# A change to a kernel

A Trainium2 kernel in Tile. Each change is traced through the code before it is run; then its result is given, and at the end why.

## The inputs

From the reference program:

~~~python
kernel_name = 'mk_flamingo_gated_d4_seqx_r8_c6f1cf'
~~~

The reference program's inputs, by name, type and shape:

~~~text
x: float32 [4, 256, 128]
ctx_1024: float32 [4, 256, 128]
mask_BxSxS2_bk0: bool [4, 256, 256]
g_xattn: float32 [4]
g_ffn: float32 [4]
L0_xattn_Wq: float32 [128, 128]
L0_xattn_Wk: float32 [128, 128]
L0_xattn_Wv: float32 [128, 128]
L0_xattn_Wo: float32 [128, 128]
L0_ffn_W_Q: float32 [128, 128]
L0_ffn_W_K: float32 [128, 128]
L0_ffn_W_O: float32 [128, 128]
L0_ffn_W_inv: float32 [128, 128]
L0_ffn_V_fwd: float32 [8, 128, 64]
L0_ffn_W_fwd: float32 [8, 128, 64]
L0_ffn_U_fwd: float32 [8, 128, 64]
L0_ffn_b_fwd: float32 [8, 128]
L0_ffn_V_inv: float32 [8, 128, 64]
L0_ffn_W_inv_exp: float32 [8, 128, 64]
L0_ffn_U_inv: float32 [8, 128, 64]
L0_ffn_b_inv: float32 [8, 128]
L0_ffn_router_w1: float32 [128, 128]
L0_ffn_router_b1: float32 [128]
L0_ffn_router_w2: float32 [8, 128]
L0_ffn_router_b2: float32 [8]
L0_ffn_alpha_bi: float32 []
L0_ffn_expert_bias: float32 [8]
L1_xattn_Wq: float32 [1024, 128]
L1_xattn_Wkv: float32 [2048, 128]
L1_xattn_Wo: float32 [128, 1024]
L1_xattn_nbias: float32 [1]
L1_ffn_centroids: float32 [8, 128]
L1_ffn_gamma: float32 [8, 128]
L1_ffn_beta: float32 [8, 128]
L1_ffn_W1: float32 [8, 512, 128]
L1_ffn_b1: float32 [8, 512]
L1_ffn_W2: float32 [8, 128, 512]
L1_ffn_b2: float32 [8, 128]
L2_ffn_kernel: float32 [128, 128]
L2_ffn_bias: float32 [128]
L2_ffn_a: float32 [128, 16]
L2_ffn_b: float32 [16, 128]
L3_xattn_ln_l_w: float32 [128]
L3_xattn_ln_l_b: float32 [128]
L3_xattn_ln_c_w: float32 [128]
L3_xattn_ln_c_b: float32 [128]
L3_xattn_Wq: float32 [128, 1024]
L3_xattn_Wkv: float32 [128, 2048]
L3_xattn_Wo: float32 [1024, 128]
L3_xattn_bo: float32 [128]
L3_ffn_gate_w: float32 [8, 128]
L3_ffn_gate_k: float32 [8, 128, 512]
L3_ffn_up_k: float32 [8, 128, 512]
L3_ffn_down_k: float32 [8, 512, 128]
L3_ffn_sh_gate: float32 [128, 256]
L3_ffn_sh_up: float32 [128, 256]
L3_ffn_sh_down: float32 [256, 128]
~~~

## The kernel

This version passes the check below. Parts that the changes do not touch are left out, as marked.

~~~python
import math
from contextlib import ExitStack
import numpy as np
import concourse.bass as bass
import concourse.tile as tile
from concourse import bass_isa, mybir
from concourse._compat import with_exitstack
from concourse.masks import make_identity
F32 = mybir.dt.float32
U8 = mybir.dt.uint8
I32 = mybir.dt.int32
AF = mybir.ActivationFunctionType
ALU = mybir.AluOpType
AX = mybir.AxisListType
P = 128
B, S, D = 4, 256, 128
T = S // P
G = 2
GT = G * T
GN = G * S
H = 16
E = 8
# ... lines 23 to 27 left out
def flamingo_kernel(ctx: ExitStack, tc: tile.TileContext, a: dict, out: bass.AP):
    nc = tc.nc
    const = ctx.enter_context(tc.tile_pool(name="const", bufs=1))
    wts = ctx.enter_context(tc.tile_pool(name="wts", bufs=1))
    work = ctx.enter_context(tc.tile_pool(name="work", bufs=2))
    small = ctx.enter_context(tc.tile_pool(name="small", bufs=4))
    dram = ctx.enter_context(tc.tile_pool(name="dram", bufs=2, space=bass.MemoryType.DRAM))
    psum = ctx.enter_context(tc.tile_pool(name="psum", bufs=2, space=bass.MemoryType.PSUM))
    def ps_mm(shape, name):
        return psum.tile(shape, F32, tag="mm", name=name, bufs=6)
    def ps_out(shape, name):
        return psum.tile(shape, F32, tag="po", name=name, bufs=2)
    def ps_pair(name):
        return [ps_mm([P, 512], f"{name}_{i}") for i in range(2)]
    def feat(name):
        return work.tile([P, GN], F32, tag="feat", name=name, bufs=8)
    def big(shape, name):
        return work.tile(shape, F32, tag="big", name=name, bufs=4)
    copies = [0]
    def evac(dst, src):
        copies[0] += 1
        if copies[0] % 2:
            nc.vector.tensor_copy(dst, src)
        else:
            nc.scalar.copy(dst, src)
# ... lines 53 to 57 left out
    def load(name, shape, src, tag=None):
# ... lines 59 to 67 left out
    def load_wide(i, src, down=False):
        t = wide0[:, i, :]
        if down:
            t = t.rearrange("p (c d) -> p c d", c=4)
            src = src.rearrange("(c p) d -> p c d", p=P)
        nc.sync.dma_start(out=t, in_=src)
        return t
    ctxT = load("ctxT", [P, B * S], a["ctxT"])
# ... lines 76 to 86 left out
    ):
# ... lines 88 to 90 left out
        f0b.append(load(bb, [E, D], a[bb]))
# ... lines 92 to 96 left out
    ctx_tm = load("ctx_tm", [P, B, T, D], a["ctx"].rearrange("b (t p) d -> p b t d", p=P))
    maskT = wts.tile([P, B, T, S], U8, name="maskT")
    nc.sync.dma_start(out=maskT, in_=a["maskT"].rearrange("b (t p) q -> p b t q", p=P))
    nb1 = load("nb1", [P, 1], a["L1x_nbias"].partition_broadcast(P))
    wq1 = load("wq1", [P, 1024], a["L1x_WqT"], tag="xwq")
    wkv1 = load("wkv1", [P, 2048], a["L1x_WkvT"], tag="xwkv")
    wo1 = load("wo1", [P, 8, D], a["L1x_WoT"].rearrange("(c p) d -> p c d", p=P), tag="xwo")
# ... lines 104 to 110 left out
    lnlw = load("lnlw", [P, 1], a["L3x_ln_l_w"])
    lnlb = load("lnlb", [P, 1], a["L3x_ln_l_b"])
    lncw = load("lncw", [P, 1], a["L3x_ln_c_w"])
    lncb = load("lncb", [P, 1], a["L3x_ln_c_b"])
    bo3 = load("bo3", [1, D], a["L3x_bo"])
    gwT = load("gwT", [P, E], a["L3f_gate_wT"])
    shg = load("shg", [P, 256], a["L3f_sh_gate"])
    shu = load("shu", [P, 256], a["L3f_sh_up"])
    shd = load("shd", [P, 2, D], a["L3f_sh_down"].rearrange("(c p) d -> p c d", p=P))
    ident = const.tile([P, P], F32, name="ident")
    make_identity(nc, ident)
    tri = const.tile([P, S], F32, name="tri")
    nc.gpsimd.memset(tri, 1.0)
    nc.gpsimd.affine_select(
        out=tri, in_=tri, pattern=[[1, S]], compare_op=ALU.is_ge, fill=0.0, base=0, channel_multiplier=-1
# ... lines 126 to 131 stand in the diff
        out=below, in_=below, pattern=[[1, E], [-1, E]], compare_op=ALU.is_gt, fill=0.0, base=0, channel_multiplier=0
    )
    nth = const.tile([1, 16, E], F32, name="nth")
    nc.gpsimd.iota(nth, pattern=[[1, 16], [0, E]], base=0, channel_multiplier=0, allow_small_or_imprecise_dtypes=True)
    zero = const.tile([P, D], F32, name="zero")
    nc.gpsimd.memset(zero, 0.0)
    nval = const.tile([P, T], F32, name="nval")
    nc.gpsimd.iota(nval, pattern=[[P, T]], base=1, channel_multiplier=1, allow_small_or_imprecise_dtypes=True)
    neghalf = const.tile([P, T], F32, name="neghalf")
    nc.gpsimd.memset(neghalf, -0.5)
    ones = const.tile([1, P], F32, name="ones")
    nc.gpsimd.memset(ones, 1.0)
    nmx = []
    for i in range(2):
# ... lines 146 to 152 stand in the diff
    nc.vector.tensor_tensor(row8, row8, ident.rearrange("p (j e) -> p j e", j=4), ALU.mult)
    nc.vector.tensor_reduce(ones8, row8.rearrange("p j e -> p (j e)"), AX.X, ALU.add)
    def values8(name):
# ... lines 156 to 165 stand in the diff
    rn = const.tile([P, T], F32, name="rn")
    nc.vector.reciprocal(rn, nval)
    gn0 = const.tile([P, T], F32, name="gn0")
    nc.vector.tensor_scalar(gn0, rn, tg[:, 4:5], None, ALU.mult)
    rbias0 = const.tile([P, E], F32, name="rbias0")
    nc.vector.tensor_tensor(rbias0, rb0, eb0, ALU.add)
    wmax = const.tile([P, 1], F32, name="wmax")
    nc.vector.tensor_reduce(wmax, wk2, AX.X, ALU.max, apply_absolute_value=True)
    wall = const.tile([P, 1], F32, name="wall")
    nc.gpsimd.partition_all_reduce(wall, wmax, P, bass_isa.ReduceOp.max)
    wscale = const.tile([P, 1], F32, name="wscale")
    nc.vector.tensor_scalar(wscale, wall, 1.0 / 7.0, None, ALU.mult)
    rscale = const.tile([P, 1], F32, name="rscale")
    nc.vector.reciprocal(rscale, wscale)
    wq2 = const.tile([P, D], F32, name="wq2")
    nc.vector.tensor_scalar(wq2, wk2, rscale, ROUND, ALU.mult, ALU.add)
    nc.vector.tensor_scalar(wq2, wq2, ROUND, 7.0, ALU.subtract, ALU.min)
    nc.vector.tensor_scalar(wq2, wq2, -8.0, wscale, ALU.max, ALU.mult)
    def layernorm(src, dst, name):
        st = small.tile([P, T, 6], F32, tag="bnst", name=f"st_{name}")
        mv = small.tile([P, T, 2], F32, tag="bnmv", name=f"mv_{name}")
        for t in range(T):
            nc.vector.bn_stats(st[:, t, :], src[:, t, :])
            nc.vector.bn_aggr(mv[:, t, :], st[:, t, :])
        ve = small.tile([P, T], F32, tag="bnve", name=f"ve_{name}")
        nc.gpsimd.tensor_scalar(ve, mv[:, :, 1], EPS, None, ALU.add)
        rs = small.tile([P, T], F32, tag="bnrs", name=f"rs_{name}")
        nc.gpsimd.tensor_tensor(rs, ve, neghalf, ALU.pow)
        for t in range(T):
            o, i = dst(t), src[:, t, :]
            if len(o.shape) > 2:
# ... lines 197 to 203 stand in the diff
        pt = ps_mm([P, S], f"pt_{name}")
        for t in range(T):
            nc.tensor.transpose(pt[:, t * P : (t + 1) * P], src[:, t, :], ident)
        evac(dst, pt)
    def project(w, src, name):
        pp = ps_mm([P, GN], f"pp_{name}")
        nc.tensor.matmul(pp, lhsT=w, rhs=src, start=True, stop=True)
        o = feat(name)
        evac(o, pp)
        return o
    def heads8(dst, product, engine, name):
        for cp in range(2):
            pt = ps_mm([P, 2, S], f"h8_{name}_{cp}")
            for ci in range(2):
                product(pt[:, ci, :], 2 * cp + ci)
            engine(dst[:, 2 * cp : 2 * cp + 2, :], pt)
    def turned_heads(src):
        def product(out, c):
            for t in range(T):
                nc.tensor.transpose(out[:, t * P : (t + 1) * P], src[:, t, c].rearrange("p j e -> p (j e)"), ident)
        return product
    def attention8(batches, start, finish, layer):
        rows = [slice(32 * j, 32 * j + 32) for j in range(4)]
        class Batch:
            def __init__(self, b):
                self.b, self.name = b, f"a{layer}_{b}"
                self.qp, self.kp, self.va = start(b)
                self.oT = [feat(f"oTp_{self.name}_{n}").rearrange("p (c q) -> p c q", c=2) for n in range(2)]
                self.qm = [feat(f"qm_{self.name}_{n}").rearrange("p (c q) -> p c q", c=2) for n in range(2)]
            def scores(self, c):
                self.sc = [ps_mm([P, T, S], f"sc_{self.name}_{c}_{j}") for j in range(4)]
                for qt in range(T):
                    for j, r in enumerate(rows):
                        nc.tensor.matmul(
                            self.sc[j][:, qt, :],
                            lhsT=self.qp[r, c, qt * P : (qt + 1) * P],
                            rhs=self.kp[r, c, :],
                            start=True,
                            stop=True,
                        )
# ... lines 244 to 246 left out
            def less_max(self, c):
                pm = ps_out([P, S], f"pm_{self.name}_{c}")
                for t in range(T):
                    nc.tensor.transpose(
                        pm[:, t * P : (t + 1) * P], nmx[c % 2][:, t].rearrange("p j e -> p (j e)"), ident
                    )
                nc.vector.tensor_tensor(self.qm[c // 2][:, c % 2, :], pm, self.qp[:, c, :], ALU.add)
            def weights(self, c):
                st = [ps_mm([P, T, S], f"st_{self.name}_{c}_{j}") for j in range(4)]
                for kt in range(T):
                    for j, r in enumerate(rows):
                        nc.tensor.matmul(
                            st[j][:, kt, :],
                            lhsT=self.kp[r, c, kt * P : (kt + 1) * P],
# ... lines 261 to 265 left out
                for n in range(2):
                    pw = work.tile([P, 2, T, S], F32, tag="pr", name=f"pw_{self.name}_{c}_{n}", bufs=4)
                    for i in range(2):
                        nc.scalar.activation(pw[:, i], st[2 * n + i], AF.Exp, scale=SCALE8)
                    out.append(pw)
                return out
            def values(self, c, pw):
                if c % 2 == 0:
                    self.po = ps_out([P, 2, S], f"po_{self.name}_{c}")
                for kt in range(T):
                    for j, r in enumerate(rows):
                        nc.tensor.matmul(
                            self.po[r, c % 2, :],
                            lhsT=self.va[:, kt, 4 * c + j, :],
                            rhs=pw[j // 2][:, j % 2, kt, :],
                            start=(kt == 0),
                            stop=(kt == T - 1),
                        )
# ... lines 284 to 290 stand in the diff
                    for c in range(4):
                        nc.tensor.transpose(
                            pf[:, 4 * c : 4 * c + 4, :].rearrange("p h e -> p (h e)"),
                            self.oT[c // 2][:, c % 2, t * P : (t + 1) * P],
                            ident,
                        )
                    nc.vector.reciprocal(rs[:, t, :], pf[:, :, 8])
                    nc.vector.tensor_tensor(
                        o[:, t], pf[:, :, 0:8], rs[:, t, :].unsqueeze(2).to_broadcast([P, H, 8]), ALU.mult
                    )
                return o.rearrange("p t h e -> p t (h e)")
        def after(a, c, pw):
            a.values(c, pw)
            if c == 3:
                finish(a.b, a.divided())
        a = Batch(batches[0])
        a.scores(0)
        a.maxima(0)
        behind, following = None, None
        for n in range(4 * len(batches)):
            c = n % 4
            if c == 2 and n // 4 + 1 < len(batches):
                following = Batch(batches[n // 4 + 1])
            ahead = a if c < 3 else following
            if ahead:
                ahead.scores((c + 1) % 4)
            a.less_max(c)
            if ahead:
                ahead.maxima((c + 1) % 4)
            pw = a.weights(c)
            if behind:
                after(*behind)
            behind = (a, c, pw)
            if c == 3:
# ... lines 325 to 422 stand in the diff
        nc.vector.tensor_tensor(o, o, idx8, ALU.mult)
        first = small.tile([P, GT], F32, tag="first", name=f"first_{name}")
        nc.vector.tensor_reduce(first, o, AX.X, ALU.min)
        nc.vector.tensor_tensor(o, idx8, first.unsqueeze(2).to_broadcast([P, GT, E]), ALU.is_equal)
        return o
    def softmax8(lg, n, name):
        m = small.tile([P, n], F32, tag="smm", name=f"smm_{name}")
        nc.vector.tensor_reduce(m, lg, AX.X, ALU.max)
        nc.vector.tensor_tensor(lg, lg, m.unsqueeze(2).to_broadcast([P, n, E]), ALU.subtract)
        nc.scalar.activation(lg, lg, AF.Exp)
        s = small.tile([P, n], F32, tag="sms", name=f"sms_{name}")
        nc.vector.tensor_reduce(s, lg, AX.X, ALU.add)
        nc.vector.reciprocal(s, s)
        nc.vector.tensor_tensor(lg, lg, s.unsqueeze(2).to_broadcast([P, n, E]), ALU.mult)
    def down(h, w, n, name):
        py = ps_out([P, GT, D], f"py_{name}")
# ... lines 439 to 447 left out
    for layer, k in ((1, 1), (3, 2)):
        for g in range(B // G):
            t = dram.tile([blocks(k) * BLOCK, D], F32, tag=f"rows{layer}", name=f"rows_f{layer}_{g}")
            nc.sync.dma_start(
                out=t.rearrange("(j p) d -> p j d", p=P), in_=zero.unsqueeze(1).to_broadcast([P, blocks(k), D])
            )
            slots_of[f"f{layer}_{g}"] = t
    class Routed:
        def __init__(self, hots, src, name):
# ... lines 457 to 487 left out
            base = small.tile([P, GT, E], F32, tag="base", name=f"base_{name}", bufs=2)
# ... lines 489 to 523 left out
        def run(self, weights, width, up):
# ... lines 525 to 528 left out
            def down(j, h, w):
# ... lines 530 to 532 left out
                nc.scalar.copy(self.ys[:, j, :], py)
                if j % 4 == 3 or j == n - 1:
                    nc.sync.dma_start(out=bv[:, j // 4 * 4 : j + 1, :], in_=self.ys[:, j // 4 * 4 : j + 1, :])
            behind = None
            for j in range(n):
                pt = ps_mm([P, P], f"pt_{name}_{j}")
                nc.tensor.transpose(pt, self.xs[:, j, :], ident)
                h, w = up(self, j, pt, f"{name}_{j}")
                if behind:
                    down(*behind)
                behind = (j, h, w)
            down(*behind)
            out = []
            for i, si in enumerate(self.slots):
                y = feat(f"yg_{name}_{i}").rearrange("p (t d) -> p t d", t=GT)
# ... lines 548 to 551 left out
                out.append(y)
            return out
    def start0(b):
        cb = ctxT[:, b * S : (b + 1) * S]
        qk = big([P, 2, 4, S], f"qk0_{b}")
        qp, kp = qk[:, 0], qk[:, 1]
        def key_heads(out, c):
            nc.tensor.matmul(out, lhsT=wk0[:, c, :], rhs=cb, start=True, stop=True)
        heads8(kp, key_heads, lambda o, i: nc.scalar.activation(o, i, AF.Identity, bias=ones8), f"kp0_{b}")
        va = values8(f"a0_{b}")
        pv = ps_mm([P, T, H, 8], f"pv0_{b}")
        for t in range(T):
            nc.tensor.matmul(
                pv[:, t].rearrange("p h e -> p (h e)"), lhsT=cb[:, t * P : (t + 1) * P], rhs=wv0, start=True, stop=True
# ... lines 566 to 579 stand in the diff
            nc.tensor.matmul(pf[:, t, :], lhsT=oT[:, t * P : (t + 1) * P], rhs=wo0, start=True, stop=True)
        nc.vector.scalar_tensor_tensor(x[b], pf, tg[:, 0:1], x[b], ALU.mult, ALU.add)
    for _ in attention8(range(B), start0, finish0, 0):
        pass
    for g in range(B // G):
        xT = feat(f"f0x_{g}")
        cT = feat(f"f0c_{g}")
        pc = ps_out([P, GN], f"f0pc_{g}")
        for i in range(G):
            xn = normed(x[G * g + i], f"x0f_{g}_{i}")
            transposed(xT[:, i * S : (i + 1) * S], xn, f"f0_{g}_{i}")
            nc.tensor.matmul(pc[:, i * S : (i + 1) * S], lhsT=xn[:, 0, :], rhs=tri, start=True, stop=False)
            nc.tensor.matmul(
                pc[:, i * S + P : (i + 1) * S], lhsT=xn[:, 1, :], rhs=tri[:, 0:P], start=False, stop=True
            )
        evac(cT, pc)
        q0 = project(f0["L0f_WQT"], xT, f"f0q_{g}")
        k0 = project(f0["L0f_WKT"], cT, f"f0k_{g}")
        qs = [q0, project(f0["L0f_WinvT"], q0, f"f0iq_{g}")]
        ks = [k0, project(f0["L0f_WinvT"], k0, f"f0ik_{g}")]
        plg = ps_out([P, 2, GT, E], f"f0lg_{g}")
        for br in range(2):
            ph = ps_mm([P, GN], f"f0ph_{g}_{br}")
            nc.tensor.matmul(ph, lhsT=f0["L0f_w1T"], rhs=qs[br], start=True, stop=True)
            hT = feat(f"f0h_{g}_{br}")
            nc.scalar.activation(hT, ph, AF.Gelu, bias=b1c0)
# ... lines 606 to 609 left out
        lg = small.tile([P, 2 * GT, E], F32, tag="lg", name=f"f0w_{g}")
# ... lines 611 to 619 left out
        for br in range(2):
# ... lines 621 to 630 left out
            wb = big([P, 4, GN], f"f0wb_{g}_{br}")
# ... lines 632 to 634 left out
            wB.append(wb)
        po = ps_out([P, GN], f"f0po_{g}")
        for br in range(2):
            nc.tensor.matmul(po, lhsT=f0b[br], rhs=wT[br], start=(br == 0), stop=False)
        def products(br, c):
            cs = slice(c * P, (c + 1) * P)
            pp = ps_pair(f"f0pp_{g}_{br}_{c}")
            nc.tensor.matmul(pp[0], lhsT=f0v[br][:, cs], rhs=qs[br], start=True, stop=True)
            nc.tensor.matmul(pp[1], lhsT=f0w[br][:, cs], rhs=ks[br], start=True, stop=True)
            pr = work.tile([P, 2, 512], F32, tag="pr", name=f"f0pr_{g}_{br}_{c}", bufs=4)
            nc.scalar.copy(pr[:, 0, :], pp[1])
            nc.vector.tensor_tensor(pr[:, 1, :], pp[0], pr[:, 0, :], ALU.mult)
            nc.gpsimd.tensor_tensor(pr[:, 0, :], wB[br][:, c, :], pr[:, 1, :], ALU.mult)
            return pr
        def summed(br, c, pr):
            nc.tensor.matmul(po, lhsT=f0u[br][:, c, :], rhs=pr[:, 0, :], start=False, stop=(br == 1 and c == 3))
        behind = []
        for br in range(2):
            for c in range(4):
                behind.append((br, c, products(br, c)))
                if len(behind) > 3:
                    summed(*behind.pop(0))
        for args in behind:
            summed(*args)
        oT = feat(f"f0o_{g}")
        evac(oT, po)
        pf = ps_mm([P, GT, D], f"f0pf_{g}")
        for t in range(GT):
            nc.tensor.matmul(pf[:, t, :], lhsT=oT[:, t * P : (t + 1) * P], rhs=f0["L0f_WOT"], start=True, stop=True)
# ... lines 664 to 670 stand in the diff
            pr = work.tile([P, 2, 512], F32, tag="pr", name=f"pr_{name}", bufs=4)
            for jj in range(2):
                nc.vector.scalar_tensor_tensor(pr[:, jj, :], sc[jj], 0.125, neg, ALU.mult, ALU.add)
# ... lines 674 to 686 stand in the diff
            f = normed(x[G * g + i], f"x1f_{g}_{i}", tag="fe")
            transposed(feT[:, i * S : (i + 1) * S], f, f"f1x_{g}_{i}")
            fe.append(f)
        ne = [normed(f, f"x1n_{g}_{i}", tag="ne") for i, f in enumerate(fe)]
        psc = ps_out([P, GT, E], f"f1sc_{g}")
        for t in range(GT):
            nc.tensor.matmul(psc[:, t, :], lhsT=feT[:, t * P : (t + 1) * P], rhs=centT, start=True, stop=True)
        sc = small.tile([P, GT, E], F32, tag="lg", name=f"f1s_{g}")
        nc.vector.tensor_copy(sc, psc)
        m = small.tile([P, GT], F32, tag="smm", name=f"f1m_{g}")
        nc.vector.tensor_reduce(m, sc, AX.X, ALU.max)
        hot = first_is_max(sc, m, f"f1_{g}")
        r = Routed([hot], lambda t: ne[t // T][:, t % T, :], f"f1_{g}")
        al = small.tile([P, GT], F32, tag="al", name=f"f1al_{g}")
        nc.scalar.activation(al, m, AF.Sigmoid)
        pw = ps_mm([E, GN], f"f1pw_{g}")
        for t in range(GT):
            nc.tensor.matmul(pw[:, t * P : (t + 1) * P], lhsT=hot[:, t, :], rhs=ident, start=True, stop=True)
        hotT = work.tile([E, GN], F32, tag="neg", name=f"f1hT_{g}")
        evac(hotT, pw)
        pb = ps_out([P, GT, D], f"f1pb_{g}")
        for t in range(GT):
            nc.tensor.matmul(pb[:, t, :], lhsT=hotT[:, t * P : (t + 1) * P], rhs=b2r, start=True, stop=True)
        acc = work.tile([P, GT, D], F32, tag="acc", name=f"f1acc_{g}")
# ... lines 711 to 720 stand in the diff
        e = r.expert(j, [mybir.EngineType.DVE])
        nc.vector.tensor_copy(st, we1[:, bass.ds(e, 1), 0:1030].rearrange("p o n -> p (o n)"))
        hT = work.tile([P, P], F32, tag="xT", name=f"xT_{name}")
        nc.vector.tensor_scalar(hT, pt, st[:, 1028:1029], st[:, 1029:1030], ALU.mult, ALU.add)
        pp = ps_mm([P, 4, P], f"ph_{name}")
        h = feat(f"h_{name}").rearrange("p (f q) -> p f q", f=4)
        for f in range(4):
            nc.tensor.matmul(
                pp[:, f, :], lhsT=st[:, f * P : (f + 1) * P], rhs=hT, start=True, stop=True
            )
        for f in range(4):
            ph, bf = pp[:, f, :], st[:, 1024 + f : 1025 + f]
            if f < 2:
                nc.scalar.activation(h[:, f, :], ph, AF.Relu, bias=bf)
            else:
                nc.vector.tensor_scalar(h[:, f, :], ph, bf, 0.0, ALU.add, ALU.max)
        return h, st[:, 512:1024]
    for g, (r, fe, al, acc) in enumerate(groups1):
        (y,) = r.run(we1, 1030, up1)
        nc.vector.tensor_tensor(acc, acc, y, ALU.add)
        for t in range(GT):
            ft = fe[t // T][:, t % T, :]
            xt = x[G * g + t // T][:, t % T, :]
            nc.vector.scalar_tensor_tensor(acc[:, t, :], acc[:, t, :], al[:, t : t + 1], ft, ALU.mult, ALU.add)
            nc.vector.scalar_tensor_tensor(xt, acc[:, t, :], tg[:, 5:6], xt, ALU.mult, ALU.add)
    we3 = expert_weights("we3", 1536, a["L3f_experts"])
    wq3 = load("wq3", [P, 1024], a["L3x_Wq"], tag="xwq")
    wkv3 = load("wkv3", [P, 2048], a["L3x_Wkv"], tag="xwkv")
    wo3 = load("wo3", [P, 8, D], a["L3x_Wo"].rearrange("(c p) d -> p c d", p=P), tag="xwo")
    def start2(b):
        xpad = big([P, 2, T, 4, 4, 32], f"xpad_{b}")
        nc.gpsimd.memset(xpad, 0.0)
        qk = big([P, 2, 4, S], f"qk2_{b}")
        qp, kp = qk[:, 0], qk[:, 1]
        for t in range(T):
            nc.gpsimd.tensor_copy(
                xpad[:, 1, t, :, :, 0:8], ctx_tm[:, b, t, :].rearrange("p (c j e) -> p c j e", c=4, j=4)
            )
        nc.gpsimd.memset(xpad[:, 1, :, :, :, 8:9], 1.0)
        heads8(kp, turned_heads(xpad[:, 1]), nc.scalar.copy, f"kp2_{b}")
        va = values8(f"a2_{b}")
        nc.gpsimd.tensor_copy(va[:, :, :, 0:8], ctx_tm[:, b].rearrange("p t (h e) -> p t h e", e=8))
        layernorm(x[b], lambda t: xpad[:, 0, t, :, :, 0:8], f"x2a_{b}")
        heads8(qp, turned_heads(xpad[:, 0]), nc.vector.tensor_copy, f"qp2_{b}")
        return qp, kp, va
# ... lines 766 to 772 stand in the diff
        z = work.tile([17, S], F32, tag="z", name=f"z_{b}", bufs=1)
        nc.gpsimd.memset(z, 1.0)
        evac(z[0:16, :], pz)
        pf = ps_mm([P, T, D], f"pf2_{b}")
        for t in range(T):
            ts = slice(t * P, (t + 1) * P)
            nc.tensor.matmul(pf[:, t, :], lhsT=xT[:, ts], rhs=wq2, start=True, stop=False)
            nc.tensor.matmul(pf[:, t, :], lhsT=z[:, ts], rhs=wb2, start=False, stop=True)
        nc.vector.scalar_tensor_tensor(x[b], pf, tg[:, 6:7], x[b], ALU.mult, ALU.add)
    for _ in attention8(range(B), start2, finish2, 2):
        pass
    def clipped_exp(sc, name):
        pr = work.tile([P, 2, 512], F32, tag="pr", name=f"pr_{name}", bufs=4)
        for jj in range(2):
# ... lines 787 to 807 stand in the diff
        nc.vector.tensor_tensor(dst, pp[1], sl, ALU.mult)
    def route3(g):
        xT = feat(f"f3x_{g}")
        xs = []
        for i in range(G):
            xn = normed(x[G * g + i], f"x3f_{g}_{i}", tag="ne")
            transposed(xT[:, i * S : (i + 1) * S], xn, f"f3_{g}_{i}")
            xs.append(xn)
        plg = ps_out([P, GT, E], f"f3lg_{g}")
        for t in range(GT):
            nc.tensor.matmul(plg[:, t, :], lhsT=xT[:, t * P : (t + 1) * P], rhs=gwT, start=True, stop=True)
        sc = small.tile([P, GT, E], F32, tag="lg", name=f"f3s_{g}")
        nc.vector.tensor_copy(sc, plg)
        softmax8(sc, GT, f"f3_{g}")
        m = small.tile([P, GT], F32, tag="top", name=f"f3m_{g}")
        nc.vector.tensor_reduce(m, sc, AX.X, ALU.max)
        hot1 = first_is_max(sc, m, f"f3a_{g}")
        rest = small.tile([P, GT, E], F32, tag="rest", name=f"f3r_{g}")
        nc.vector.scalar_tensor_tensor(rest, hot1, -2.0, sc, ALU.mult, ALU.add)
        m2 = small.tile([P, GT], F32, tag="top", name=f"f3m2_{g}")
        nc.vector.tensor_reduce(m2, rest, AX.X, ALU.max)
        hot2 = first_is_max(rest, m2, f"f3b_{g}")
        r = Routed([hot1, hot2], lambda t: xs[t // T][:, t % T, :], f"f3_{g}")
        hs = big([P, 2, GN], f"f3hs_{g}")
        for f in range(2):
            fs = slice(f * P, (f + 1) * P)
            pp = ps_pair(f"pp_f3sh_{g}_{f}")
            nc.tensor.matmul(pp[0], lhsT=shg[:, fs], rhs=xT, start=True, stop=True)
            nc.tensor.matmul(pp[1], lhsT=shu[:, fs], rhs=xT, start=True, stop=True)
            gated(hs[:, f, :], pp, f"f3sh_{g}_{f}")
        acc = work.tile([P, GT, D], F32, tag="acc", name=f"f3acc_{g}")
# ... lines 839 to 848 stand in the diff
        e = r.expert(j, [mybir.EngineType.DVE])
        nc.vector.tensor_copy(st, we3[:, bass.ds(e, 1), 0:1024].rearrange("p o n -> p (o n)"))
        e = r.expert(j, [mybir.EngineType.Activation])
        nc.scalar.copy(wd, we3[:, bass.ds(e, 1), 1024:1536].rearrange("p o n -> p (o n)"))
        xT = work.tile([P, P], F32, tag="xT", name=f"xT_{name}")
        nc.vector.tensor_copy(xT, pt)
        pp = ps_pair(f"pp_{name}")
        for i in range(2):
            for f in range(4):
                nc.tensor.matmul(
                    pp[i][:, f * P : (f + 1) * P],
                    lhsT=st[:, 512 * i + f * P : 512 * i + (f + 1) * P],
                    rhs=xT,
# ... lines 862 to 864 left out
        h = feat(f"h_{name}")
        gated(h, pp, name)
        return h.rearrange("p (f q) -> p f q", f=4), wd
    for g, (r, weight, acc) in enumerate(groups3):
        for y, w in zip(r.run(we3, 1536, up3), weight):
            for t in range(GT):
                nc.vector.scalar_tensor_tensor(
                    acc[:, t, :], y[:, t, :], w[:, t : t + 1], acc[:, t, :], ALU.mult, ALU.add
                )
        for i in range(G):
            b = G * g + i
            nc.vector.scalar_tensor_tensor(
                x[b], acc[:, i * T : (i + 1) * T, :], tg[:, 7:8], x[b], ALU.mult, ALU.add
# ... lines 878 to 967 left out
~~~

## The check

Each version is built for the chip and then run in the instruction-level simulator with its race detector on. The run must end, and the outputs must be finite and agree with the reference within bounds. A version can fail by a data race, a semaphore race, a deadlock, NaN or inf, wrong values, a read of memory that it has not written, or a refusal by the build. The simulator fills memory that was never written with NaN and refuses most reads of bytes that still belong to an earlier tile. Tile gives a tile its slot at its first write; tiles of one tag take their slots in the order in which the code first writes them, while other ready work may be reordered; a deadlock over slots is found when the kernel is built.

## Change 1, to the kernel above

~~~diff
--- before.py
+++ after.py
@@ -126,6 +126,17 @@
     )
     idx8 = const.tile([P, GT, E], F32, name="idx8")
     nc.gpsimd.iota(idx8, pattern=[[0, GT], [1, E]], base=-E, channel_multiplier=0, allow_small_or_imprecise_dtypes=True)
+    sel64 = const.tile([P, 2, P], F32, name="sel64")
+    nc.gpsimd.memset(sel64, 1.0)
+    nc.gpsimd.affine_select(
+        out=sel64.rearrange("p c (j r) -> p c j r", j=2),
+        in_=sel64.rearrange("p c (j r) -> p c j r", j=2),
+        pattern=[[-64, 2], [-32, 2], [0, 64]],
+        compare_op=ALU.is_equal,
+        fill=0.0,
+        base=0,
+        channel_multiplier=1,
+    )
     below = const.tile([P, E, E], F32, name="below")
     nc.gpsimd.memset(below, float(BLOCK))
     nc.gpsimd.affine_select(
@@ -146,7 +157,7 @@
         t = const.tile([P, T, 4, 32], F32, name=f"nmx{i}")
         nc.gpsimd.memset(t, 0.0)
         nmx.append(t)
-    row8 = work.tile([P, 4, 32], F32, tag="s1k", bufs=4, name="row8")
+    row8 = work.tile([P, 4, 32], F32, tag="s1k", bufs=3, name="row8")
     nc.gpsimd.memset(row8, 0.0)
     nc.gpsimd.memset(row8[:, :, 8:9], 1.0)
     ones8 = const.tile([P, 1], F32, name="ones8")
@@ -156,10 +167,6 @@
         t = work.tile([P, T, H, 32], F32, tag="va", name=f"va_{name}")
         nc.gpsimd.memset(t, 0.0)
         nc.gpsimd.memset(t[:, :, :, 8:9], 1.0)
-        return t
-    def values64(name):
-        t = work.tile([P, T, H, 65], F32, tag="va", name=f"va_{name}")
-        nc.gpsimd.memset(t[:, :, :, 64:65], 1.0)
         return t
     tg = const.tile([P, 8], F32, name="tg")
     nc.scalar.activation(tg, gates, AF.Tanh)
@@ -197,7 +204,7 @@
                 i = i.rearrange("p (c j e) -> p c j e", c=4, j=4)
             nc.vector.tensor_scalar(o, i, mv[:, t, 0:1], rs[:, t : t + 1], ALU.subtract, ALU.mult)
     def normed(src, name, tag="ln"):
-        o = work.tile([P, T, D], F32, tag=tag, name=name, bufs=3 if tag == "ln" else 4)
+        o = work.tile([P, T, D], F32, tag=tag, name=name, bufs=4 if tag == "fe" else 2)
         layernorm(src, lambda t: o[:, t, :], name)
         return o
     def transposed(dst, src, name):
@@ -284,7 +291,7 @@
                 if c % 2 == 1:
                     nc.vector.tensor_copy(self.oT[c // 2], self.po)
             def divided(self):
-                o = work.tile([P, T, H, 8], F32, tag="s1k", bufs=4, name=f"o_{self.name}")
+                o = work.tile([P, T, H, 8], F32, tag="s1k", bufs=3, name=f"o_{self.name}")
                 rs = small.tile([P, T, H], F32, tag="rs", name=f"rs_{self.name}")
                 for t in range(T):
                     pf = ps_mm([P, H, 32], f"pfo_{self.name}_{t}")
@@ -325,98 +332,132 @@
                 a, following = following, None
             yield
         after(*behind)
-    def wide_heads(w, src, name):
-        o = big([P, 8, S], name)
-        for cp in range(4):
-            pp = ps_mm([P, 2, S], f"pw_{name}_{cp}")
+    class Heads64:
+        def __init__(self, b, name):
+            self.b, self.name = b, name
+            self.qh = big([P, 8, S], f"qh_{name}")
+            self.kh = big([P, 8, S], f"kh_{name}")
+            self.va = work.tile([P, T, H, 64], F32, tag="va", name=f"va_{name}")
+            self.prs, self.oT = {}, {}
+        def wide(self, dst, w, src, cp):
+            pp = ps_mm([P, 2, S], f"pw_{self.name}_{cp}")
             for ci in range(2):
                 c = 2 * cp + ci
                 nc.tensor.matmul(pp[:, ci, :], lhsT=w[:, c * P : (c + 1) * P], rhs=src, start=True, stop=True)
-            evac(o[:, 2 * cp : 2 * cp + 2, :], pp)
-        return o
-    def attention64(qh, srcT, wkv, va, weigh, eps, wo, bias, x_b, gate, name):
-        kh = wide_heads(wkv[:, 0:1024], srcT, f"kh_{name}")
-        for t in range(T):
-            for n in range(2):
-                pv = ps_mm([P, 8, 64], f"pv_{name}_{t}_{n}")
-                nc.tensor.matmul(
-                    pv.rearrange("p h e -> p (h e)"),
-                    lhsT=srcT[:, t * P : (t + 1) * P],
-                    rhs=wkv[:, 1024 + 512 * n : 1024 + 512 * (n + 1)],
-                    start=True,
-                    stop=True,
-                )
-                evac(va[:, t, 8 * n : 8 * n + 8, 0:64], pv)
-        on = big([P, T, H, 64], f"on_{name}")
-        onf = on.rearrange("p t h e -> p t (h e)")
-        oT = big([P, 8, S], f"oT_{name}")
-        def scores(c):
-            sc = ps_pair(f"sc_{name}_{c}")
+            evac(dst[:, 2 * cp : 2 * cp + 2, :], pp)
+        def project(self, cp):
+            self.wide(self.qh, self.wq, self.qT, cp)
+            self.wide(self.kh, self.wkv, self.srcT, cp)
+        def project_values(self, t, n):
+            pv = ps_mm([P, 8, 64], f"pv_{self.name}_{t}_{n}")
+            nc.tensor.matmul(
+                pv.rearrange("p h e -> p (h e)"),
+                lhsT=self.srcT[:, t * P : (t + 1) * P],
+                rhs=self.wkv[:, 1024 + 512 * n : 1024 + 512 * (n + 1)],
+                start=True,
+                stop=True,
+            )
+            evac(self.va[:, t, 8 * n : 8 * n + 8, :], pv)
+        def scores(self, c):
+            sc = ps_pair(f"sc_{self.name}_{c}")
             for kt in range(T):
                 for jj in range(2):
                     r = slice(64 * jj, 64 * jj + 64)
                     nc.tensor.matmul(
                         sc[jj][:, kt * S : (kt + 1) * S],
-                        lhsT=kh[r, c, kt * P : (kt + 1) * P],
-                        rhs=qh[r, c, :],
+                        lhsT=self.kh[r, c, kt * P : (kt + 1) * P],
+                        rhs=self.qh[r, c, :],
                         start=True,
                         stop=True,
                     )
-            return weigh(sc, f"{name}_{c}")
-        def values(c, pr):
-            po = ps_out([P, T, 2, 65], f"po_{name}_{c}")
-            for qt in range(T):
-                for jj in range(2):
-                    for kt in range(T):
+            self.prs[c] = self.weigh(sc, f"{self.name}_{c}")
+        def values(self, cp):
+            po = ps_out([P, 2, S], f"po_{self.name}_{cp}")
+            ps = ps_mm([P, S], f"ps_{self.name}_{cp}")
+            pr = [self.prs.pop(2 * cp + ci) for ci in range(2)]
+            for ci in range(2):
+                for kt in range(T):
+                    for jj in range(2):
                         nc.tensor.matmul(
-                            po[:, qt, jj, :],
-                            lhsT=pr[:, jj, kt * S + qt * P : kt * S + (qt + 1) * P],
-                            rhs=va[:, kt, 2 * c + jj, :],
+                            po[64 * jj : 64 * jj + 64, ci, :],
+                            lhsT=self.va[:, kt, 4 * cp + 2 * ci + jj, :],
+                            rhs=pr[ci][:, jj, kt * S : (kt + 1) * S],
                             start=(kt == 0),
                             stop=(kt == T - 1),
                         )
-            rs = small.tile([P, T, 2], F32, tag="rs", name=f"rs_{name}_{c}")
-            if eps is None:
-                nc.vector.reciprocal(rs, po[:, :, :, 64])
+            for kt in range(T):
+                for k in range(4):
+                    nc.tensor.matmul(
+                        ps[32 * k : 32 * k + 32, :],
+                        lhsT=tri[:, P : P + 32],
+                        rhs=pr[k // 2][:, k % 2, kt * S : (kt + 1) * S],
+                        start=(kt == 0),
+                        stop=(kt == T - 1),
+                    )
+            self.oT[cp] = feat(f"oT_{self.name}_{cp}").rearrange("p (c q) -> p c q", c=2)
+            nc.scalar.copy(self.oT[cp], po)
+            self.rs = work.tile([P, S], F32, tag="s1k", bufs=3, name=f"rs_{self.name}_{cp}")
+            if self.eps is None:
+                nc.vector.reciprocal(self.rs, ps)
             else:
-                nc.vector.tensor_scalar(rs, po[:, :, :, 64], eps, None, ALU.add)
-                nc.vector.reciprocal(rs, rs)
-            nc.vector.tensor_tensor(
-                on[:, :, 2 * c : 2 * c + 2, :],
-                po[:, :, :, 0:64],
-                rs.unsqueeze(3).to_broadcast([P, T, 2, 64]),
-                ALU.mult,
-            )
-        def turned(cp):
-            pt = ps_mm([P, 2, S], f"pt_{name}_{cp}")
+                nc.vector.tensor_scalar(self.rs, ps, self.eps, None, ALU.add)
+                nc.vector.reciprocal(self.rs, self.rs)
+        def divide(self, cp):
+            pb = ps_mm([P, 2, S], f"pb_{self.name}_{cp}")
             for ci in range(2):
-                c = 2 * cp + ci
-                for t in range(T):
-                    nc.tensor.transpose(
-                        pt[:, ci, t * P : (t + 1) * P], onf[:, t, c * P : (c + 1) * P], ident
+                nc.tensor.matmul(pb[:, ci, :], lhsT=sel64[:, ci, :], rhs=self.rs, start=True, stop=True)
+            nc.vector.tensor_tensor(self.oT[cp], self.oT[cp], pb, ALU.mult)
+        def output(self):
+            pf = ps_mm([P, T, D], f"pf_{self.name}")
+            for t in range(T):
+                if self.bias is not None:
+                    nc.tensor.matmul(pf[:, t, :], lhsT=ones, rhs=self.bias, start=True, stop=False)
+                for c in range(8):
+                    nc.tensor.matmul(
+                        pf[:, t, :],
+                        lhsT=self.oT[c // 2][:, c % 2, t * P : (t + 1) * P],
+                        rhs=self.wo[:, c, :],
+                        start=(c == 0 and self.bias is None),
+                        stop=(c == 7),
                     )
-            nc.scalar.copy(oT[:, 2 * cp : 2 * cp + 2, :], pt)
-        prs = {0: scores(0), 1: scores(1)}
-        for c in range(8):
-            if c + 2 < 8:
-                prs[c + 2] = scores(c + 2)
-            values(c, prs.pop(c))
-            if c % 2 == 0 and c > 0:
-                turned(c // 2 - 1)
-        turned(3)
-        pf = ps_mm([P, T, D], f"pf_{name}")
+            nc.vector.scalar_tensor_tensor(x[self.b], pf, self.gate, x[self.b], ALU.mult, ALU.add)
+    def attention64(batches, start, done):
+        a = start(batches[0])
+        a.project(0)
+        a.scores(0)
+        a.scores(1)
         for t in range(T):
-            if bias is not None:
-                nc.tensor.matmul(pf[:, t, :], lhsT=ones, rhs=bias, start=True, stop=False)
-            for c in range(8):
-                nc.tensor.matmul(
-                    pf[:, t, :],
-                    lhsT=oT[:, c, t * P : (t + 1) * P],
-                    rhs=wo[:, c, :],
-                    start=(c == 0 and bias is None),
-                    stop=(c == 7),
-                )
-        nc.vector.scalar_tensor_tensor(x_b, pf, gate, x_b, ALU.mult, ALU.add)
+            for n in range(2):
+                a.project_values(t, n)
+        behind, following = None, None
+        for n in range(4 * len(batches)):
+            cp, last = n % 4, n // 4 + 1 == len(batches)
+            if cp < 3:
+                a.project(cp + 1)
+                a.scores(2 * cp + 2)
+                a.scores(2 * cp + 3)
+            elif not last:
+                following.project(0)
+                following.scores(0)
+                following.scores(1)
+            a.values(cp)
+            if behind:
+                behind[0].divide(behind[1])
+                if behind[1] == 3:
+                    behind[0].output()
+                    done(behind[0].b)
+            behind = (a, cp)
+            if cp == 1 and not last:
+                following = start(batches[n // 4 + 1])
+            if cp >= 2 and not last:
+                following.project_values(cp - 2, 0)
+                following.project_values(cp - 2, 1)
+            if cp == 3:
+                a = following
+            yield
+        behind[0].divide(3)
+        behind[0].output()
+        done(behind[0].b)
     def first_is_max(s, m, name):
         o = small.tile([P, GT, E], F32, tag="hot", name=f"hot_{name}")
         nc.vector.tensor_tensor(o, s, m.unsqueeze(2).to_broadcast([P, GT, E]), ALU.is_equal)
@@ -566,14 +607,14 @@
             )
         evac(va[:, :, :, 0:8], pv)
         xn = normed(x[b], f"x0a_{b}")
-        xT = work.tile([P, S], F32, tag="s1k", bufs=4, name=f"xT0_{b}")
+        xT = work.tile([P, S], F32, tag="s1k", bufs=3, name=f"xT0_{b}")
         transposed(xT, xn, f"x0_{b}")
         def query_heads(out, c):
             nc.tensor.matmul(out, lhsT=wq0[:, c, :], rhs=xT, start=True, stop=True)
         heads8(qp, query_heads, nc.vector.tensor_copy, f"qp0_{b}")
         return qp, kp, va
     def finish0(b, o):
-        oT = work.tile([P, S], F32, tag="s1k", bufs=4, name=f"oT0_{b}")
+        oT = work.tile([P, S], F32, tag="s1k", bufs=3, name=f"oT0_{b}")
         transposed(oT, o, f"o0_{b}")
         pf = ps_mm([P, T, D], f"pf0_{b}")
         for t in range(T):
@@ -664,7 +705,7 @@
         for t in range(GT):
             xt = x[G * g + t // T][:, t % T, :]
             nc.vector.scalar_tensor_tensor(xt, pf[:, t, :], gn0[:, t % T : t % T + 1], xt, ALU.mult, ALU.add)
-    def attend1(b):
+    def start1(b):
         neg = work.tile([P, 512], F32, tag="neg", name=f"neg_{b}")
         nc.vector.tensor_scalar(neg, maskT[:, b].rearrange("p t q -> p (t q)"), -1e32, None, ALU.mult)
         def sparse(sc, name):
@@ -674,13 +715,13 @@
             nc.scalar.activation(pr, pr, AF.Relu, bias=nb1)
             nc.gpsimd.tensor_tensor(pr, pr, pr, ALU.mult)
             return pr
+        a = Heads64(b, f"a1_{b}")
+        a.weigh, a.eps, a.wq, a.wkv, a.wo, a.bias, a.gate = sparse, 1e-32, wq1, wkv1, wo1, None, tg[:, 1:2]
+        a.srcT = ctxT[:, b * S : (b + 1) * S]
         xn = normed(x[b], f"x1a_{b}")
-        xT = work.tile([P, S], F32, tag="s1k", bufs=4, name=f"xT1_{b}")
-        transposed(xT, xn, f"x1_{b}")
-        qh = wide_heads(wq1, xT, f"qh1_{b}")
-        attention64(
-            qh, ctxT[:, b * S : (b + 1) * S], wkv1, values64(f"a1_{b}"), sparse, 1e-32, wo1, None, x[b], tg[:, 1:2], f"a1_{b}"
-        )
+        a.qT = work.tile([P, S], F32, tag="qT", name=f"xT1_{b}")
+        transposed(a.qT, xn, f"x1_{b}")
+        return a
     def route1(g):
         fe, feT = [], feat(f"f1x_{g}")
         for i in range(G):
@@ -711,10 +752,11 @@
         nc.vector.tensor_copy(acc, pb)
         return r, fe, al, acc
     groups1 = []
-    for g in range(B // G):
-        for i in range(G):
-            attend1(G * g + i)
-        groups1.append(route1(g))
+    def done1(b):
+        if b % G == G - 1:
+            groups1.append(route1(b // G))
+    for _ in attention64(range(B), start1, done1):
+        pass
     we1 = expert_weights("we1", 1030, a["L1f_experts"])
     def up1(r, j, pt, name):
         st = work.tile([P, 1030], F32, tag="pr", name=f"st_{name}", bufs=4)
@@ -766,7 +808,7 @@
     def finish2(b, o):
         nc.vector.scalar_tensor_tensor(x[b], o, tg[:, 2:3], x[b], ALU.mult, ALU.add)
         xn = normed(x[b], f"x2f_{b}")
-        xT = work.tile([P, S], F32, tag="s1k", bufs=4, name=f"xT2_{b}")
+        xT = work.tile([P, S], F32, tag="s1k", bufs=3, name=f"xT2_{b}")
         transposed(xT, xn, f"x2_{b}")
         pz = ps_mm([16, S], f"pz_{b}")
         nc.tensor.matmul(pz, lhsT=wa2, rhs=xT, start=True, stop=True)
@@ -787,21 +829,22 @@
             nc.vector.tensor_scalar(pr[:, jj, :], sc[jj], 88.0, -88.0, ALU.min, ALU.max)
         nc.scalar.activation(pr, pr, AF.Exp, scale=0.125)
         return pr
-    def affine_transposed(src, w, bias, name):
+    def affine_transposed(src, w, bias, name, tag):
         pt = ps_mm([P, S], f"pt_{name}")
         for t in range(T):
             nc.tensor.transpose(pt[:, t * P : (t + 1) * P], src[:, t, :], ident)
-        o = work.tile([P, S], F32, tag="s1k", name=name, bufs=4)
+        o = work.tile([P, S], F32, tag=tag, name=name)
         nc.vector.tensor_scalar(o, pt, w, bias, ALU.mult, ALU.add)
         return o
-    def attend3(b):
+    def start3(b):
+        a = Heads64(b, f"a3_{b}")
+        a.weigh, a.eps, a.wq, a.wkv, a.wo, a.bias, a.gate = clipped_exp, None, wq3, wkv3, wo3, bo3, tg[:, 3:4]
         cn = normed(ctx_tm[:, b], f"c3_{b}")
-        cnT = affine_transposed(cn, lncw, lncb, f"cT3_{b}")
+        a.srcT = affine_transposed(cn, lncw, lncb, f"cT3_{b}", "cT")
         xl = normed(x[b], f"x3a_{b}")
         ll = normed(xl, f"x3l_{b}")
-        lT = affine_transposed(ll, lnlw, lnlb, f"lT3_{b}")
-        qh = wide_heads(wq3, lT, f"qh3_{b}")
-        attention64(qh, cnT, wkv3, values64(f"a3_{b}"), clipped_exp, None, wo3, bo3, x[b], tg[:, 3:4], f"a3_{b}")
+        a.qT = affine_transposed(ll, lnlw, lnlb, f"lT3_{b}", "qT")
+        return a
     def gated(dst, pp, name):
         sl = feat(f"sl_{name}")
         nc.scalar.activation(sl, pp[0], AF.Silu)
@@ -839,10 +882,11 @@
         nc.scalar.copy(acc, down(hs, shd, 2, f"f3s_{g}"))
         return r, (m, m2), acc
     groups3 = []
-    for g in range(B // G):
-        for i in range(G):
-            attend3(G * g + i)
-        groups3.append(route3(g))
+    def done3(b):
+        if b % G == G - 1:
+            groups3.append(route3(b // G))
+    for _ in attention64(range(B), start3, done3):
+        pass
     def up3(r, j, pt, name):
         st = work.tile([P, 1024], F32, tag="pr", name=f"st_{name}", bufs=4)
         wd = work.tile([P, 512], F32, tag="neg", name=f"wd_{name}")
~~~

### Trace

1. Hunks, in diff order.
   - `sel64` is a new const [P, 2, P], filled by memset and affine_select.
   - Tag "s1k" goes from 4 to 3 bufs.
   - `values64` is removed, with its 65th ones column in "va".
   - `normed` bufs: "ln" goes 3→2, "ne" 4→2, and "fe" stays 4.
   - `wide_heads` and `attention64` become the class `Heads64` plus a pipelined generator. They use tags big, va, mm, po, feat, s1k and pr.
   - `attend1`/`attend3` become `start1`/`start3` with new tags "qT" and "cT". `done1`/`done3` call the routes.

2. Is `sel64` right? The pattern `[[-64, 2], [-32, 2], [0, 64]]` with `channel_multiplier=1` gives p − 64c − 32j over c, j, r. The 1.0 survives only at p = 64c + 32j, for all 64 r. `pb[:, ci, :]` therefore broadcasts row 64ci + 32jj of `rs` to output partitions 64jj..64jj+63. `ps` puts head k at `32 * k`, with k = 2ci + jj, which is the same row. The layout agrees.

3. Does `lhsT=tri[:, P : P + 32]` hold ones? `tri` keeps 1.0 where q − p ≥ 0, and q = 128..159 exceeds every p ≤ 127. All entries are 1, so `ps` receives sums over keys, accumulated over kt = 0, 1.

4. PSUM flags. In `ps`, four groups are open in one bank, but each sits in its own 32-partition quadrant. The Trainium skill's PSUM page says groups in different quadrants of one bank are independent, because `first_mm` clears bits per bank and quadrant. In `po`, the jj groups cover quadrants 0-1 and 2-3. ci=1 starts only after ci=0 has stopped, and clearing bits leaves ci=0's data in place. `po` is 2·256·4 = 2048 bytes, exactly one bank. Nothing is lost here.

5. Shapes in `values`: lhsT is `va[:, kt, 4cp+2ci+jj, :]`, [128, 64], and rhs is [128, 256]. The output is 64 partitions by 256. Row 64jj+e of chunk c = 2cp+ci matches `wo[:, c, :]`, whose rows are c·128 + 64jj + e. These operands are consistent.

6. Which `rs` does `divide` read? `values` ends with `self.rs = work.tile(...)`, one attribute per object, filled by the reciprocal. `divide(cp)` uses `rhs=self.rs` together with `self.oT[cp]`, which is keyed by cp. The loop runs `a.values(cp)` first, and only then `behind[0].divide(behind[1])`.
   - n=0: `values(0)` binds rs to tile rs_0. `behind` is None, then becomes (a, 0).
   - n=1: `values(1)` rebinds a.rs to rs_1. `divide(0)` then multiplies oT[0], heads 0..3, by the reciprocals of heads 4..7.
   - n=2: `values(2)` rebinds to rs_2, so `divide(1)` uses heads 8..11's sums.
   - n=3: `values(3)` rebinds to rs_3, so `divide(2)` uses heads 12..15's sums.
   - n=4: a is batch 1, and `values(0)` binds the other object's rs. `divide(3)` on batch 0 reads rs_3, which is correct.
   - The last trip, n=15, repeats the fault for cp=2. The final `behind[0].divide(3)` is right.

   So three of four head groups in every batch of layers 1 and 3 are divided by other heads' sums, and rs_0 through to its reciprocal is never used by `divide`. Python binding decides this, so no schedule changes it.

7. Could a build-time deadlock come earlier? "pr" has 4 bufs. At each trip the two live tiles plus two new ones make 4, and `values` pops two before the next scores. At cp=3, a's chunks 6, 7 plus following's 0, 1 also make 4. "big" holds qh and kh for a; following's pair is first written at cp=3, after a's last scores at cp=2. `hs` in route3(0) is written at n=8, when of the qh/kh pairs only batch 2's need be live; batch 3's pair is first written at n=11, after `hs` can be read out. "feat" peaks at about 5 oT tiles before `output`, then the route's few, out of 8.

8. "neg" has 2 bufs, with write order neg_0, neg_1, neg_2 (n=5), hotT (n=8), neg_3 (n=9). neg_1 is last read at n=6, so hotT can take its slot. neg_3 can take the slot freed by hotT while neg_2 stays live until n=10, since slots come from a free pool. "va", "qT" and "cT" hold two batches each in 2 slots. No cycle appears in the printed lines; the Routed lines that may use tags are left out.

9. "ln" with 2: in `start3`, cn is read by its transposes before ll is written, so ll can take cn's slot. "ne" with 2 covers one group; whether `run` reads `src` again is left out. "s1k" with 3: the new rs tiles are used at once.

10. Space per partition: sel64 +1 KiB, qT +2, cT +2, s1k −1, ln −1, ne −2, va −0.25 KiB. Net growth is about 0.75 KiB; the total cannot be formed because tiles are left out.

11. First reads: `va` is written over all 64 columns by `project_values` for t=0 and 1 (cp=2 and 3) before the next batch's `values(0)`. `qh`/`kh` chunks 2cp, 2cp+1 are projected before their scores. No unwritten read is seen.

12. Can step 6 end other than in finite errors? In layer 1 a head row whose relu weights are all zero has reciprocal near 1e32. Correctly paired, it meets a zero numerator; mispaired, it may meet a nonzero one and grow towards overflow. Whether such rows occur depends on mask and bias values not printed.

13. The stale pairing in `divide` is certain and alters most heads in two layers, whose results also feed argmax routing. The forecast is wrong values, with overflow as the lesser possibility and a slot or space refusal as a small one.

Verdict before the run: it gives wrong values (chance of passing: 4 in 100).

### Result

The version produced NaN or inf.

~~~text
NonfiniteError: st_x1f_1_0_2922 has 2 nonfinite elements, 0.26041666666666663%
~~~

## Trying a fix

Step 6 found this fault, and step 12 the overflow. In `st_x1f_1_0_2922`, `x1f_1_0` is g=1, i=0: statistics of `x[2]` after layer 1, with 2 nonfinite elements. Each `rs` must stay bound to its `cp`; the overlap of `values` and `divide` can stay.

~~~diff
--- before.py
+++ after.py
@@ -339,5 +339,5 @@
             self.kh = big([P, 8, S], f"kh_{name}")
             self.va = work.tile([P, T, H, 64], F32, tag="va", name=f"va_{name}")
-            self.prs, self.oT = {}, {}
+            self.prs, self.oT, self.rs = {}, {}, {}
         def wide(self, dst, w, src, cp):
             pp = ps_mm([P, 2, S], f"pw_{self.name}_{cp}")
@@ -397,14 +397,15 @@
             self.oT[cp] = feat(f"oT_{self.name}_{cp}").rearrange("p (c q) -> p c q", c=2)
             nc.scalar.copy(self.oT[cp], po)
-            self.rs = work.tile([P, S], F32, tag="s1k", bufs=3, name=f"rs_{self.name}_{cp}")
+            rs = work.tile([P, S], F32, tag="s1k", bufs=3, name=f"rs_{self.name}_{cp}")
+            self.rs[cp] = rs
             if self.eps is None:
-                nc.vector.reciprocal(self.rs, ps)
+                nc.vector.reciprocal(rs, ps)
             else:
-                nc.vector.tensor_scalar(self.rs, ps, self.eps, None, ALU.add)
-                nc.vector.reciprocal(self.rs, self.rs)
+                nc.vector.tensor_scalar(rs, ps, self.eps, None, ALU.add)
+                nc.vector.reciprocal(rs, rs)
         def divide(self, cp):
             pb = ps_mm([P, 2, S], f"pb_{self.name}_{cp}")
             for ci in range(2):
-                nc.tensor.matmul(pb[:, ci, :], lhsT=sel64[:, ci, :], rhs=self.rs, start=True, stop=True)
+                nc.tensor.matmul(pb[:, ci, :], lhsT=sel64[:, ci, :], rhs=self.rs[cp], start=True, stop=True)
             nc.vector.tensor_tensor(self.oT[cp], self.oT[cp], pb, ALU.mult)
         def output(self):
~~~

`divide(cp)` now multiplies `oT[cp]` by its own reciprocals, so an empty layer 1 row gives 0 times about 1e32, which is 0. Two `rs` tiles are live at a time where one slot sufficed before; "s1k" has 3 and no other user inside `attention64`. No tile is added. What remains is a value fault, perhaps in the routes, that the nonfinite stop hid; that seems unlikely. Chance of passing: 88 in 100.

The patched version passed the check.

The pass confirms that, with reciprocals kept by `cp`, the whole version builds and agrees with the reference; the patched version was not run on a chip. The patch cures the fault and gives up neither the late `divide` nor any part of the change. The forecast's "no other user inside `attention64`" partly guesses at left-out lines: `done` calls the routes there, and parts of `Routed` are not printed. Its contrast of two live `rs` tiles with one slot before is wrong at a batch's end: the unpatched version already kept `rs_3` for `divide(3)` while the next batch's `values(0)` made its own `rs`.

## Why change 1 failed

An attribute read after a later call has rebound it names the later tile. Python settles that while the program is traced, so Tile orders the reads of a wrong tile correctly and no race shows. Before the change, `values(c, pr)` made `rs` as a local name and multiplied by it in the same call.

The magnitude decides which failure shows. In layer 1 a mispaired reciprocal near 1e32 leaves a product that is still finite and reaches `x` through `output`. The next `normed` calls `bn_stats`, which squares deviations, and any deviation above about 1.8e19 then passes fp32's range. That some row sums to zero is inferred from the result, since the mask and bias values are not printed. A chip would be harmed too, since the built program reads the wrong tile; not run.

The trace in hindsight. Step 6 found the cause, and its trip-by-trip pairing recounts correctly. The forecast failed in the ranking of step 13. Step 12 rightly saw the 1e32 reciprocal meeting a nonzero numerator and left it open, because the mask and bias values are not printed; step 13 made overflow "the lesser possibility".

Two printed facts pointed the other way. The guard `1e-32` behind `AF.Relu` suggests that empty rows may occur, and layer 1 mispairs the reciprocals of heads 4 to 15, which is 4·12·256 = 12288 head rows; one empty row that meets a large enough numerator is enough. Step 12 also stopped at "grow towards overflow" without naming a reader that squares the value.

The space sum of step 10 recounts to 0.75 KiB. The slot counts of steps 7 to 9 raise no fault, and the patched version passes with those pools unchanged. Step 9's "the new rs tiles are used at once" is false all the same: `divide` never reads `rs_0` to `rs_3` in their own pairing within the trip that makes them, `rs_0` is not read by it at all, and `rs_3` is read again one trip later by `divide(3)`. Three slots cover that.

To carry over. When a software-pipelined rewrite divides one trip late, check that each deferred operand still names its own trip's tile when it is read. If a wrong pairing involves a reciprocal guarded by a tiny epsilon, carry its magnitude to the next op that squares before choosing wrong values over inf.
